# A change to a kernel

A Trainium2 kernel in raw Bass. Each change is traced through the code before it is run; then its result is given, and at the end why.

## The inputs

The reference program's inputs, by name, type and shape:

~~~text
L0_attn_x: float32 [16, 512, 128]
L0_attn_qkv_w: float32 [384, 128]
L0_attn_qkv_b: float32 [384]
L0_attn_proj_w: float32 [128, 128]
L0_attn_proj_b: float32 [128]
L0_ffn_router_w: float32 [160, 128]
L0_ffn_expert_bias: float32 [160]
L0_ffn_w_gate: float32 [160, 64, 128]
L0_ffn_w_down: float32 [160, 128, 64]
L0_ffn_w_gate_shared: float32 [64, 128]
L0_ffn_w_down_shared: float32 [128, 64]
L0_c: float32 [16, 128]
L0_wmod: float32 [128, 768]
~~~

## The kernel

This version passes the check below. Parts that the changes do not touch are left out, as marked.

~~~python
from contextlib import ExitStack
import concourse.bass as bass
import concourse.mybir as mybir
from concourse.alu_op_type import AluOpType as ALU
F32, BF16, I32, U32 = mybir.dt.float32, mybir.dt.bfloat16, mybir.dt.int32, mybir.dt.uint32
ACT = mybir.ActivationFunctionType
AX = mybir.AxisListType
P = 128
NB, S, D = 16, 512, 128
NT = S // P
H, HD = 16, 8
NE, TOPK, INTER = 160, 8, 64
NPAGE = NE + NB * S * TOPK // P
# ... lines 14 to 29 left out
class Events:
    def __init__(self, sem, names):
        self.sem, self.names, self.k = sem, names, 0
    def done(self, ins, name):
        assert self.names[self.k % len(self.names)] == name, (name, self.names[self.k % len(self.names)])
        self.k += 1
        ins.then_inc(self.sem, 1)
    def wait(self, eng, name, n):
        wait(eng, self.sem, n * len(self.names) + self.names.index(name) + 1)
def wait(eng, sem, value):
    if not isinstance(value, int) or value > 0:
        eng.wait_ge(sem, value)
    if not isinstance(value, int) and eng.engine == mybir.EngineType.SP:
        apart(eng)
def apart(eng):
    eng.nop(nofuse=True)
def merge(*streams):
    timed = []
    for order, (steps, start, end, *lag) in enumerate(streams):
        share = (end - start) / len(steps)
        for k, step in enumerate(steps):
            for j, (name, f) in enumerate(step.items()):
                at = start + share * (k + 0.5 + j * (lag[0] if lag else 0.9) / max(len(step) - 1, 1))
                timed.append((at, order, k, j, {name: f}))
# ... lines 54 to 58 left out
def build(nc, x, wts, bvec, brow, wexp, wds, const, constb, out):
    with ExitStack() as ctx:
        def sb(name, shape, dt=F32):
            return ctx.enter_context(nc.sbuf_tensor(name, shape, dt))
        def sem(name):
            return ctx.enter_context(nc.semaphore(name))
# ... lines 65 to 70 left out
        nw = wts.shape[1]
        w_all = sb("w_all", [P, nw])
        col = {}
        at = 0
        for name, width in (("wq", D), ("wqr", D), ("wk", D), ("wkr", D), ("wv", D), ("wp", D), ("rw", NE),
                            ("wmod", 6 * D), ("cT", NB), ("wgs", INTER), ("bq", 1), ("bqr", 1), ("bk", 1),
                            ("bkr", 1), ("bp", 1)):
            col[name] = w_all[:, at:at + width]
            at += width
        assert at == nw
# ... lines 81 to 112 left out
        stat = sb("stat", [P, NT, 6])
        mv = sb("mv", [P, NT, 2])
        var = sb("var", [P, NT])
        rstd = sb("rstd", [P, NT])
        xn = sb("xn", [P, NT, D])
        hT = sb("hT", [P, S])
        rot_a = sb("rot_a", [P, S])
        rot_b = sb("rot_b", [P, S])
        full = sb("full", [P, S])
        rest = sb("rest", [P, S])
        part = {"q": sb("q_part", [P, 3, S], BF16), "k": sb("k_part", [P, 3, S], BF16)}
        rmax = sb("rmax", [P, 2, 8, NT])
        rmax_rest = sb("rmax_rest", [P, 64])
        rmax_part = sb("rmax_part", [P, 3, 64], BF16)
        rmax_T = sb("rmax_T", [64, 3 * P], BF16)
        oT = sb("oT", [P, 2, S])
        rden = sb("rden", [P, NT, 4])
        onorm = sb("onorm", [P, NT, D])
        on_att = sb("on_att", [P, 2, S])
        onT, att = on_att[:, 0, :], on_att[:, 1, :]
        stat2 = sb("stat2", [P, NT, 6])
        mv2 = sb("mv2", [P, NT, 2])
        var2 = sb("var2", [P, NT])
        rstd2 = sb("rstd2", [P, NT])
        xn2 = sb("xn2", [P, NT, D])
        h2T = sb("h2T", [P, S])
        h2 = sb("h2", [P, NT, D])
        logit = sb("logit", [P, NT, NE])
        free_rows = sb("free_rows", [P, GRP, D])
# ... lines 142 to 147 stand in the diff
        pos_s = sb("pos_s", [P, NT * TOPK], U32)
        pos_all = sb("pos_all", [P, NB, NT * TOPK], U32)
        wts_all = sb("wts_all", [P, NB, NT * TOPK])
        step_p = sb("step_p", [P, 2, NE])
        place = xn2[:, :, :].rearrange("p t d -> p (t d)")[:, 0:2 * NE].rearrange("p (t k) -> p t k", k=NE)
        junk = on_att[:, :, :].rearrange("p a t -> p (a t)").bitcast(BF16)[:, 0:TOPK * NE] \
            .rearrange("p (k e) -> p k e", k=TOPK)
        page_bc = sb("page_bc", [P, 2, NE])
        rows = sb("rows", [1, 2, NE])
        filled = sb("filled", [1, NE], BF16)
        fill = sb("fill", [1, NE])
        total = sb("total", [1, NE])
        total_i = sb("total_i", [1, NE], I32)
        full_i = sb("full_i", [1, NE], I32)
        newp = sb("newp", [1, NE])
        endp = sb("endp", [1, NE])
        cur = sb("cur", [1, NE])
        curd = sb("curd", [1, NE])
        nextp = sb("nextp", [1, 1])
        bank = [ctx.enter_context(nc.psum_tensor(f"bank{i}", [P, 512], F32)) for i in range(8)]
        MX, ST, PV, MA, MB = bank[0:2], bank[2:5], bank[5], bank[6], bank[7]
        s_const, s_x, s_zero, s_set, s_zfill, s_rest = (
            sem(n) for n in ("s_const", "s_x", "s_zero", "s_set", "s_zfill", "s_rest"))
        s_modd, s_modp, s_moda = sem("s_modd"), sem("s_modp"), sem("s_moda")
        pre_d = Events(sem("pre_d"), ["stats", "aggr", "var", "xn", "q_a", "q_b", "q", "k_a", "k_b", "k", "v"])
        pre_g = Events(sem("pre_g"), ["rstd", "q_rest", "q_3", "k_rest", "k_3"])
        pre_a = Events(sem("pre_a"), ["hT", "q_1", "q_2", "k_1", "k_2"])
        pre_p = Events(sem("pre_p"), ["T", "q_a", "q_b", "k_a", "k_b", "v"])
        s_store = {"q": sem("s_store_q"), "k": sem("s_store_k")}
        s_mxp, s_mxd = sem("s_mxp"), sem("s_mxd")
        fin_d = Events(sem("fin_d"), ["m1", "rest", "m2", "m3"])
        s_finp, s_fina, s_mstore = sem("s_finp"), sem("s_fina"), sem("s_mstore")
        s_ldm = [sem(f"s_ldm{c}") for c in range(4)]
        s_lde = [sem(f"s_lde{c}") for c in range(4)]
        s_exp, s_exa = sem("s_exp"), sem("s_exa")
# ... lines 183 to 194 stand in the diff
        SETDONE = 9
        def plain_rows(e, n):
            for d, src in ((qd, zerob), (kd, oneb)):
                e.dma_start(d[bass.ds(n, 1), :, MAXROW:64].rearrange("o a r (g t) -> (r g) (o a) t", t=S),
                            src[:, :].rearrange("p (o t) -> p o t", o=1).broadcast_to([P, 2, S])).then_inc(s_rest, 16)
        setup = [
            {"sp": lambda e: [
                e.dma_start(xr[:, 0:NT, :], x[0].rearrange("(t p) d -> p t d", p=P)).then_inc(s_x, 16),
                e.dma_start(w_all[:, :], wts).then_inc(s_const, 16),
                e.dma_start(c_all[:, :], const).then_inc(s_const, 16),
                e.dma_start(cb_all[:, :], constb).then_inc(s_const, 16),
                e.dma_start(bv_bc[:, :], bvec.partition_broadcast(P)).then_inc(s_const, 16),
                e.dma_start(eb_row[:, :], brow).then_inc(s_const, 16),
                e.dma_start(wds_sb[:, :], wds).then_inc(s_const, 16),
                e.wait_ge(s_set, 2),
                plain_rows(e, 0),
                e.wait_ge(s_x, 16),
                e.dma_start(xr[:, NT:2 * NT, :], x[1].rearrange("(t p) d -> p t d", p=P)).then_inc(s_x, 16)]},
            {"pool": lambda e: [
                e.memset(v_ext[:, :, :, :], 0.0).then_inc(s_zero, 1),
                e.wait_ge(s_zero, 1),
                e.memset(v_ext[:, :, :, HD:HD + 1], 1.0).then_inc(s_zero, 1)],
             "dve": lambda e: [
                e.memset(zerob[:, :], 0.0).then_inc(s_set, 1),
                e.memset(oneb[:, :], 1.0).then_inc(s_set, 1),
                e.memset(mhalf[:, :], -0.5).then_inc(s_set, 1),
                e.memset(ones_row[:, :], 1.0).then_inc(s_set, 1),
                e.memset(zero_row[:, :], 0.0).then_inc(s_set, 1),
                e.memset(fill[:, :], 0.0).then_inc(s_set, 1),
# ... lines 224 to 229 left out
            {"dve": lambda e: [e.wait_ge(s_moda, 1),
                               e.tensor_scalar(sig_c[:, :], sig_c[:, :], 1.0, None, ALU.add).then_inc(s_modd, 1),
# ... lines 232 to 234 left out
                               e.tensor_tensor(silu_c[:, :], sig_c[:, :], col["cT"], ALU.mult).then_inc(s_modd, 1)]},
# ... lines 236 to 238 left out
            {"dve": lambda e: [
# ... lines 240 to 242 left out
                e.tensor_scalar(gsign[:, :, :], mod[:, 2::3, :], 0.0, 2.0, ALU.is_ge, ALU.mult).then_inc(s_modd, 1),
                e.tensor_scalar(gneg[:, :, :], mod[:, 2::3, :], -1.0, 0.25, ALU.mult, ALU.max).then_inc(s_modd, 1),
# ... lines 245 to 247 left out
                e.scalar_tensor_tensor(out=mod[:, 2::3, :], in0=gsign[:, :, :], scalar=-1.0, in1=gabs[:, :, :],
                                       op0=ALU.add, op1=ALU.mult).then_inc(s_modd, 1),
                e.tensor_scalar(mod[:, 1::3, :], mod[:, 1::3, :], 1.0, None, ALU.add).then_inc(s_modd, 1),
                e.wait_ge(s_modd, 9),
                e.tensor_scalar(ga_bp[:, :], mod[:, 2, :], col["bp"], None, ALU.mult).then_inc(s_modd, 1)]},
        ]
        MODDONE = 10
        def xtile(n, t):
            return xr[:, bass.ds(n * NT + t, 1), :].rearrange("p o d -> p (o d)")
        def seq(n):
            return xr[:, bass.ds(n * NT, NT), :]
        def mcol(j, n):
            return mod[:, j, bass.ds(n, 1)]
# ... lines 261 to 265 left out
        Z0 = (NE // GRP + S * TOPK // P // GRP) // ZG
        ZN = S * TOPK // P // GRP // ZG
        def clear(e, z):
            dst = pages[bass.ds(z * (ZG * GRP * P), ZG * GRP * P), :].rearrange("(b p r) c -> p b (r c)", b=ZG, p=P)
            src = free_rows[:, :, :].rearrange("p (o r) c -> p o (r c)", o=1).broadcast_to([P, ZG, GRP * D])
# ... lines 271 to 275 left out
        def pre(n):
            steps = []
            def ln(e):
# ... lines 279 to 281 left out
                apart(e)
                for t in range(NT):
                    last = e.bn_stats(stat[:, t, :], xtile(n, t))
                pre_d.done(last, "stats")
                pre_d.wait(e, "stats", n)
                apart(e)
                for t in range(NT):
                    last = e.bn_aggr(mv[:, t, :], stat[:, t, :])
                pre_d.done(last, "aggr")
                pre_d.wait(e, "aggr", n)
                pre_d.done(e.tensor_scalar(var[:, :], mv[:, :, 1], EPS, None, ALU.add), "var")
            def rs(e):
                pre_d.wait(e, "var", n)
                if isinstance(n, int) and n == 0:
                    e.wait_ge(s_set, 3)
                pre_g.done(e.tensor_tensor(rstd[:, :], var[:, :], mhalf[:, :], ALU.pow), "rstd")
            steps.append({"dve": ln, "pool": rs})
            def norm(e):
                pre_g.wait(e, "rstd", n)
                pre_p.wait(e, "T", n - 1)
                for t in range(NT):
                    last = e.tensor_scalar(xn[:, t, :], xtile(n, t), mv[:, t, 0:1], rstd[:, t:t + 1],
                                           ALU.subtract, ALU.mult)
                pre_d.done(last, "xn")
            def tr(e):
                pre_d.wait(e, "xn", n)
# ... lines 308 to 310 left out
                for t in range(NT):
                    last = e.transpose(MA[:, t * P:(t + 1) * P], xn[:, t, :], ident)
# ... lines 313 to 318 left out
            for w, prev in (("q", None), ("k", "q")):
# ... lines 320 to 325 left out
                def rope_a(e, w=w):
# ... lines 327 to 329 left out
                    pre_d.done(e.scalar_tensor_tensor(out=rot_a[:, :], in0=MA[:, :], scalar=col["b" + w], in1=cosT,
                                                      op0=ALU.add, op1=ALU.mult), w + "_a")
# ... lines 332 to 334 left out
                def rope_b(e, w=w):
                    pre_p.wait(e, w + "_b", n)
                    pre_d.done(e.scalar_tensor_tensor(out=rot_b[:, :], in0=MA[:, :], scalar=col["b" + w + "r"],
                                                      in1=sinT, op0=ALU.add, op1=ALU.mult), w + "_b")
                def turned(e, w=w):
                    pre_d.wait(e, w + "_b", n)
                    pre_g.wait(e, "k_rest" if w == "q" else "q_rest", n - 1 if w == "q" else n)
                    pre_d.done(e.tensor_tensor(full[:, :], rot_a[:, :], rot_b[:, :], ALU.add), w)
# ... lines 343 to 358 left out
                def store(e, w=w):
                    pre_g.wait(e, w + "_3", n)
                    stacks = (qd if w == "q" else kd)[bass.ds(n, 1)].rearrange("o a r (g t) -> (o a) r g t", t=S)
                    for first, parts in (Q_RUNS if w == "q" else K_RUNS):
                        m = len(parts)
                        for par in range(2):
                            dst = stacks[par, first * 8:(first + m) * 8].rearrange("(s r) g t -> (r g) s t", s=m)
                            src = part[w][par * 64:(par + 1) * 64, parts[0]:parts[0] + (1 if w == "q" else m), :]
                            e.dma_start(dst, src.broadcast_to([64, m, S]) if w == "q" and m > 1 else src) \
# ... lines 368 to 379 left out
            def v_keep(e):
                pre_p.wait(e, "v", n)
                pre_d.done(e.tensor_tensor(
                    vh[:, bass.ds(n, 1), :].rearrange("p o (t d) -> p (o t) d", d=D),
                    MA[:, :].rearrange("p (t d) -> p t d", d=D),
                    bv_bc[:, :].rearrange("p (o d) -> p o d", o=1).broadcast_to([P, NT, D]), ALU.add), "v")
# ... lines 386 to 405 left out
        def max_unit(n, g):
# ... lines 407 to 423 left out
            def reduce(e):
# ... lines 425 to 427 left out
                apart(e)
                for h, i, c0 in pieces:
                    last = e.tensor_tensor_reduce(
                        out=masked[:, g % 2, c0:c0 + (i + 1) * P], in0=MX[g % 2][:, c0:c0 + (i + 1) * P],
                        in1=mask_w[:, S - (i + 1) * P:S], scale=1.0, scalar=NEG, op0=ALU.add, op1=ALU.max,
# ... lines 433 to 435 left out
        def max_end(n):
            def split(e):
                flat = rmax[:, :, :, :].rearrange("p a h i -> p (a h i)")
                e.wait_ge(s_mxd, (n + 1) * 4 * UNITS)
                wait(e, s_finp, n)
                fin_d.done(e.tensor_scalar(rmax_part[:, 0, :], flat, -1.0, None, ALU.mult), "m1")
                fin_d.wait(e, "m1", n)
                fin_d.done(e.scalar_tensor_tensor(out=rmax_rest[:, :], in0=flat, scalar=-1.0,
                                                  in1=rmax_part[:, 0, :], op0=ALU.mult, op1=ALU.subtract), "rest")
# ... lines 445 to 450 left out
            def turn(e):
                fin_d.wait(e, "m3", n)
                apart(e)
# ... lines 454 to 456 left out
            def keep(e):
# ... lines 458 to 460 left out
            def store(e):
                wait(e, s_fina, n + 1)
                for par in range(2):
                    dst = qd[bass.ds(n, 1), par].rearrange("o r t -> (o r) t")[MAXROW:MAXROW + 3, :]
# ... lines 465 to 467 left out
            return {"dve": split, "pe": turn, "act": keep, "sp": store}
        def stack(d, n, c):
            return d[bass.ds(n, 1)].rearrange("o a r t -> (o a r) t")[:, 2 * c * S:(2 * c + 2) * S]
# ... lines 471 to 481 left out
        def exp_unit(n, g):
# ... lines 483 to 495 left out
            def hide(e, pick, at, width):
# ... lines 497 to 500 left out
                over = late[rows_, at:at + width]
                if m == 2:
                    over = over.rearrange("p (m q) -> p m q", m=1).broadcast_to([P // 2, 2, width])
# ... lines 504 to 528 left out
        def attend(n):
            def pv(c):
                def vx(e):
# ... lines 532 to 535 left out
                    e.activation(v_ext[:, :, 4 * c:4 * c + 4, 0:HD],
                                 vh[:, bass.ds(n, 1), :].rearrange("p o (t h d) -> p (o t) h d", t=NT, d=HD)
# ... lines 538 to 559 left out
                def norm(e):
# ... lines 561 to 567 left out
                    e.tensor_tensor(onorm[:, :, 32 * c:32 * c + 32].rearrange("p t (g d) -> p t g d", g=4),
                                    heads[:, :, :, 0:HD],
                                    rden[:, :, :].rearrange("p t (g o) -> p t g o", o=1)
                                    .broadcast_to([P, NT, 4, HD]), ALU.mult).then_inc(s_on, 1)
# ... lines 572 to 591 left out
                        todo.extend(pv(c))
            while todo_m or todo_e:
                gm, ge = [], []
                if todo_m and (not both or len(todo_m) > 4 * UNITS - LEAD):
                    gm, todo_m = todo_m[:2], todo_m[2:]
                elif todo_m:
                    gm, todo_m, ge, todo_e = todo_m[:1], todo_m[1:], todo_e[:1], todo_e[1:]
                else:
                    ge, todo_e = todo_e[:2], todo_e[2:]
                units_m, units_e = [max_unit(nm, g) for g in gm], [exp_unit(ne, g) for g in ge]
                step = {"pe": pair(*units_m, *units_e)}
                if units_m:
                    step["dve"] = lambda e, us=units_m: [u[3](e) for u in us]
                if units_e:
                    step["act"] = lambda e, us=units_e: [u[3](e) for u in us]
                steps.append(step)
                m_loads(gm)
                e_after(ge)
                if gm and not todo_m:
                    steps.append(max_end(nm))
                    steps.extend(exp_loads(nm, (0,)))
            return steps + todo + (exp_loads(nm, (1,)) if nm is not None else [])
        def scatter(e, n, t, k):
            if t == 0 and k == 0:
                post_d.wait(e, "pos_s", n)
                post_a.wait(e, "h2", n)
                wait(e, s_zfill, 16 * (Z0 + ZN * n))
                apart(e)
            e.indirect_dma_start(
# ... lines 621 to 626 stand in the diff
            def on_turn(e):
                e.wait_ge(s_on, 4 * (n + 1))
                A_.wait(e, "h2", n - 1)
                for t in range(NT):
                    last = e.transpose(MB[:, t * P:(t + 1) * P], onorm[:, t, :], ident)
# ... lines 632 to 638 stand in the diff
                A_.wait(e, "onT", n)
                P_.done(e.matmul(MB[:, :], col["wp"], onT, start=True, stop=True), "proj")
            def gate(e):
                P_.wait(e, "proj", n)
                A_.done(e.activation(att, MB[:, :], ACT.Identity, bias=ga_bp[:, bass.ds(n, 1)],
                                     scale=mcol(2, n)), "att")
            steps.append({"pe": proj, "act": gate})
            def att_turn(e):
                A_.wait(e, "att", n)
                for t in range(NT):
                    last = e.transpose(MB[:, t * P:(t + 1) * P], att[:, t * P:(t + 1) * P], ident)
                P_.done(last, "attT")
            def residual(e):
                P_.wait(e, "attT", n)
                D_.done(e.tensor_tensor(seq(n), seq(n), MB[:, :].rearrange("p (t d) -> p t d", d=D), ALU.add), "x1")
            def measure(e):
                D_.wait(e, "x1", n)
                apart(e)
                for t in range(NT):
                    last = e.bn_stats(stat2[:, t, :], xtile(n, t))
                D_.done(last, "stats")
                D_.wait(e, "stats", n)
                apart(e)
                for t in range(NT):
                    last = e.bn_aggr(mv2[:, t, :], stat2[:, t, :])
                D_.done(last, "aggr")
                D_.wait(e, "aggr", n)
                D_.done(e.tensor_scalar(var2[:, :], mv2[:, :, 1], EPS, None, ALU.add), "var")
            def rs(e):
                D_.wait(e, "var", n)
                G_.done(e.tensor_tensor(rstd2[:, :], var2[:, :], mhalf[:, :], ALU.pow), "rstd")
            steps += [{"pe": att_turn, "dve": residual}, {"dve": measure, "pool": rs}]
            def norm(e):
                G_.wait(e, "rstd", n)
                for t in range(NT):
                    last = e.tensor_scalar(xn2[:, t, :], xtile(n, t), mv2[:, t, 0:1], rstd2[:, t:t + 1],
                                           ALU.subtract, ALU.mult)
                D_.done(last, "xn")
            def turn(e):
                D_.wait(e, "xn", n)
                for t in range(NT):
                    last = e.transpose(MB[:, t * P:(t + 1) * P], xn2[:, t, :], ident)
                P_.done(last, "h2T")
            def modulate(e):
                P_.wait(e, "h2T", n)
                A_.done(e.activation(h2T[:, :], MB[:, :], ACT.Identity, bias=mcol(3, n), scale=mcol(4, n)), "h2T")
                wait(e, s_vx, 4 * (n + 1))
                A_.done(e.activation(vh[:, bass.ds(n, 1), :].rearrange("p o t -> p (o t)"), MB[:, :],
                                     ACT.Identity, bias=mcol(3, n), scale=mcol(4, n)), "h2T_keep")
            steps.append({"dve": norm, "pe": turn, "act": modulate})
            for half in range(2):
                def route(e, half=half):
                    A_.wait(e, "h2T_keep" if half == 0 else "log0", n)
                    for k in range(2):
                        t = 2 * half + k
                        e.matmul(MB[:, k * NE:(k + 1) * NE], ones_row[:, :], eb_row[:, :], start=True, stop=False)
                        last = e.matmul(MB[:, k * NE:(k + 1) * NE], h2T[:, t * P:(t + 1) * P], col["rw"],
                                        start=False, stop=True)
                    P_.done(last, f"log{half}")
                def route_keep(e, half=half):
                    P_.wait(e, f"log{half}", n)
                    if half == 0:
                        D_.wait(e, "cut", n - 1)
                    A_.done(e.activation(logit[:, 2 * half:2 * half + 2, :],
                                         MB[:, 0:2 * NE].rearrange("p (t k) -> p t k", k=NE), ACT.Identity),
                            f"log{half}")
                steps.append({"pe": route, "act": route_keep})
            def top(e):
                A_.wait(e, "log1", n)
                apart(e)
# ... lines 709 to 717 stand in the diff
            def choose(e):
                D_.wait(e, "cut", n)
                P_.wait(e, "z1", n - 1)
                D_.done(e.tensor_scalar(chosen[:, :, :], logit_cut[:, :, :], NEG, None, ALU.is_equal), "chosen")
            def count(e):
                D_.wait(e, "chosen", n)
# ... lines 724 to 733 stand in the diff
                D_.done(e.tensor_scalar(sg[:, :, :], sg[:, :, :], 1.0, None, ALU.add), "w1")
                D_.wait(e, "w1", n)
                D_.done(e.reciprocal(sg[:, :, :], sg[:, :, :]), "w2")
                D_.wait(e, "w2", n)
                D_.done(e.tensor_reduce(sg_sum[:, :], sg[:, :, :], AX.X, ALU.add), "w3")
                D_.wait(e, "w3", n)
                D_.done(e.tensor_scalar(sg_sum[:, :], sg_sum[:, :], 1e-9, None, ALU.add), "w4")
                D_.wait(e, "w4", n)
                D_.done(e.reciprocal(sg_sum[:, :], sg_sum[:, :]), "w5")
            steps.append({"act": sig, "dve": weigh})
            paging = (
                ("total", lambda e: e.tensor_tensor(total[:, :], fill[:, :], MB[0:1, 0:NE], ALU.add)),
                ("total_i", lambda e: e.tensor_scalar(total_i[:, :], total[:, :], float(P - 1), None, ALU.add)),
                ("full_i", lambda e: e.tensor_scalar(full_i[:, :], total_i[:, :], 7, None, ALU.logical_shift_right)),
                ("newp", lambda e: e.tensor_scalar(newp[:, :], full_i[:, :], -1.0, 0.0, ALU.add, ALU.max)),
                ("endp", lambda e: e.tensor_tensor_scan(endp[:, :], newp[:, :], zero_row[:, :], nextp[:, :],
                                                        ALU.add, ALU.add)),
                ("curd0", lambda e: e.tensor_tensor(curd[:, :], endp[:, :], newp[:, :], ALU.subtract)),
                ("jump0", lambda e: e.tensor_tensor(rows[:, 0, :], curd[:, :], cur[:, :], ALU.subtract)),
                ("jump", lambda e: e.tensor_scalar(rows[:, 0, :], rows[:, 0, :], float(P), -float(P), ALU.mult, ALU.add)),
                ("openrow", lambda e: e.tensor_scalar(rows[:, 1, :], cur[:, :], float(P), float(P), ALU.mult, ALU.add)),
                ("filled", lambda e: e.tensor_scalar(filled[:, :], fill[:, :], -float(P), None, ALU.add)),
                ("fill", lambda e: e.scalar_tensor_tensor(out=fill[:, :], in0=newp[:, :], scalar=-float(P),
                                                          in1=total[:, :], op0=ALU.mult, op1=ALU.add)),
                ("curd1", lambda e: e.scalar_tensor_tensor(out=curd[:, :], in0=endp[:, :], scalar=-1.0, in1=cur[:, :],
                                                           op0=ALU.add, op1=ALU.subtract)),
                ("curd2", lambda e: e.scalar_tensor_tensor(out=curd[:, :], in0=newp[:, :], scalar=0.0, in1=curd[:, :],
                                                           op0=ALU.is_gt, op1=ALU.mult)),
                ("cur", lambda e: e.tensor_tensor(cur[:, :], cur[:, :], curd[:, :], ALU.add)),
# ... lines 763 to 777 left out
                                 start=True, stop=True), "bc")
            def spread_keep(e):
                P_.wait(e, "bc", n)
                D_.wait(e, "place1", n - 1)
                A_.done(e.activation(page_bc[:, :, :].rearrange("p a k -> p (a k)"), MB[:, 0:2 * NE],
                                     ACT.Identity), "bc")
            def ends_store(e):
                D_.wait(e, "endp", n)
                e.dma_start(ends_d[:, bass.ds(n * NE, NE)], endp[:, :]).then_inc(s_ends, 16)
            for k in range(0, len(paging), 3):
                steps.append({"dve": lambda e, k=k: [page_op(e, kk) for kk in range(k, min(k + 3, len(paging)))]})
            steps.append({"pe": spread, "act": spread_keep, "sp": ends_store})
            for half in range(2):
                def rank(e, half=half):
                    if half == 0:
                        A_.wait(e, "bc", n)
                    else:
                        D_.wait(e, "zs0", n)
                    for k in range(2):
                        dst = MB[:, k * NE:(k + 1) * NE]
                        e.matmul(dst, onesb[0:1, :], filled[:, :], start=True, stop=False)
                        for t in range(2 * half + k):
                            e.matmul(dst, onesb, chosen[:, t, :], start=False, stop=False)
                        last = e.matmul(dst, upper, chosen[:, 2 * half + k, :], start=False, stop=True)
                    P_.done(last, f"z{half}")
                def where(e, half=half):
                    z = MB[:, 0:2 * NE].rearrange("p (t k) -> p t k", k=NE)
                    wide = [page_bc[:, a:a + 1, :].broadcast_to([P, 2, NE]) for a in range(2)]
                    P_.wait(e, f"z{half}", n)
                    A_.wait(e, "bc", n)
# ... lines 808 to 814 stand in the diff
                def pick(e, half=half):
                    D_.wait(e, f"place{half}", n)
                    apart(e)
                    for k in range(2):
# ... lines 819 to 825 stand in the diff
                    last = e.transpose(MB[:, t * P:(t + 1) * P], h2T[:, t * P:(t + 1) * P], ident)
                P_.done(last, "h2")
            def back_keep(e):
                P_.wait(e, "h2", n)
                wait(e, s_scat, 16 * NT * TOPK * n)
                A_.done(e.activation(h2[:, :, :], MB[:, :].rearrange("p (t d) -> p t d", d=D), ACT.Identity), "h2")
            steps.append({"pe": back, "act": back_keep})
            def keep(e):
                D_.wait(e, "pos1", n)
                wait(e, s_scat, 16 * NT * TOPK * n)
# ... lines 836 to 846 stand in the diff
        def turn_a(i, ex_=True, pre_=True, mx_=True, post_=True, scat_=True):
            streams = []
            if ex_ or mx_:
                streams.append((core(i if ex_ else None, i + 1 if mx_ else None), 0.0, 0.97, 0.95))
            if ex_:
                streams.append((exp_loads(i, (2,)), 0.27, 0.27))
                streams.append((exp_loads(i, (3,)), 0.52, 0.52))
            if isinstance(i, int) and i <= 0:
                streams.append((first_clears()[(0, 1, 5)[i + 2]:(1, 5, Z0)[i + 2]], 0.2, 0.9))
                if i > -2:
                    streams.append((x_loads(2, 4) if i == -1 else x_loads(4, 9) + x_loads(9, NB), 0.1, 0.6))
            else:
                streams.append((clears(i), 0.3, 0.7))
            if pre_ and not (isinstance(i, int) and i == -2):
                streams.append(([{"sp": lambda e: plain_rows(e, i + 2)}], 0.05, 0.05))
            if pre_:
                streams.append((pre(i + 2), 0.0, 0.85))
                streams.append((max_loads(i + 2, (0, 1)), 0.93, 0.96))
            if post_:
                streams.append((post(i - 1), 0.0, 0.97))
            if scat_:
                streams.append((scatters(i - 2), 0.0, 0.8))
            return merge(*streams)
        small = sb("small", [P, 4, PCOL])
        tab = qm[0:1, :, :, :].rearrange("p a h t -> p (a h t)").bitcast(I32)[:, 0:PCOL * P]
        table_i = sb("table_i", [P, PCOL], I32)
        arena = prob[:, :, :].rearrange("p a b -> p (a b)")
        ends_bc = arena[:, 0:NB * NE]
        ends_junk = arena[:, NB * NE:4 * NB * NE].bitcast(BF16).rearrange("p (c e) -> p c e", c=PCOL)
        w_in = arena[:, 0:4 * GRP * WROW].rearrange("p (g j w) -> p g j w", g=4, j=GRP)
# ... lines 877 to 883 left out
        y8 = vh[:, :, :].rearrange("p n t -> p (n t)").rearrange("p (i k d) -> p i k d", i=TILES, k=TOPK)
        o_sb = oT[:, :, :].rearrange("p a t -> p (a t)").rearrange("p (i d) -> p i d", d=D)
        s_wl = [sem(f"s_wl{g}") for g in range(4)]
        s_xl = [sem(f"s_xl{g}") for g in range(4)]
        s_ys = [sem(f"s_ys{g}") for g in range(4)]
        s_T, s_XT, s_G, s_H, s_Y, s_YD, s_YA = (sem(n) for n in ("s_T", "s_XT", "s_G", "s_H", "s_Y", "s_YD", "s_YA"))
        LAST = NB - 1
        table = [
# ... lines 892 to 895 left out
            {"dve": lambda e: [
                e.wait_ge(s_tab, 16),
                post_d.wait(e, "wts", LAST),
                [e.tensor_scalar(ends_junk[:, c, :], ends_bc, page_no[:, c:c + 1], 0.0, ALU.is_le, ALU.add,
                                 accum_out=small[:, 0, c:c + 1]) for c in range(PCOL)],
                [e.tensor_scalar(junk[:, c, 0:NB], ends_bc.rearrange("p (n k) -> p n k", k=NE)[:, :, NE - 1],
                                 page_no[:, c:c + 1], 0.0, ALU.is_le, ALU.add,
                                 accum_out=small[:, 1, c:c + 1]) for c in range(PCOL)][-1].then_inc(s_tabd, 1),
                e.wait_ge(s_tabd, 1),
                e.scalar_tensor_tensor(out=small[:, 2, :], in0=small[:, 1, :], scalar=-float(NE), in1=small[:, 0, :],
                                       op0=ALU.mult, op1=ALU.add).then_inc(s_tabd, 1),
# ... lines 907 to 910 left out
                e.tensor_tensor(small[:, 0, :], small[:, 0, :], small[:, 3, :], ALU.mult).then_inc(s_tabd, 1),
                e.wait_ge(s_tabd, 5),
                e.tensor_tensor(small[:, 0, :], small[:, 0, :], small[:, 2, :], ALU.add).then_inc(s_tabd, 1),
                e.wait_ge(s_tabd, 6),
                e.tensor_scalar(table_i[:, :], small[:, 0, :], float(P), float((NE - 1) * P), ALU.mult, ALU.min)
# ... lines 916 to 924 left out
        s_gbd, s_gbp, s_gba = (sem(n) for n in ("s_gbd", "s_gbp", "s_gba"))
        s_shu, s_sha, s_shd, s_shg, s_shx = (sem(n) for n in ("s_shu", "s_sha", "s_shd", "s_shg", "s_shx"))
        ones_sq = xn[:, 0, :]
        diag4 = xn2[:, :, :]
        def gate_step(q):
            def dg(e):
                if q == 0:
                    pre_p.wait(e, "v", LAST)
# ... lines 933 to 935 left out
                for a in range(4):
                    last = e.tensor_scalar(diag4[:, a, :], ident, mod[:, 5, 4 * q + a:4 * q + a + 1], None, ALU.mult)
                last.then_inc(s_gbd, 1)
            def mm(e):
                if q == 0:
                    post_a.wait(e, "h2", LAST)
# ... lines 942 to 956 left out
        def shared():
            steps = []
            for n in range(NB):
# ... lines 960 to 976 left out
                def add(e, n=n, b=b):
# ... lines 978 to 981 left out
                    e.tensor_tensor(sh_tmp[b].rearrange("p (t d) -> p t d", d=D),
                                    bank[2 * b + 1][:, :].rearrange("p (t d) -> p t d", d=D),
                                    gb_bc[:, n:n + 1, :].broadcast_to([P, NT, D]), ALU.mult).then_inc(s_shg, 1)
                    e.wait_ge(s_shg, n + 1)
                    e.tensor_tensor(seq(n), seq(n), sh_tmp[b].rearrange("p (t d) -> p t d", d=D), ALU.add) \
                     .then_inc(s_shx, 1)
                steps.append({"pe": up, "act": act})
                steps.append({"pe": down, "dve": add})
            return [steps[0]] + [st for n in range(1, NB) for st in (steps[2 * n], steps[2 * n - 1])] + [steps[-1]]
        TX, GT, YP = bank[0:2], bank[2:4], [bank[4:6], bank[6:8]]
        def b_rows(d, G):
            return d[bass.ds(G * GRP * P, GRP * P), :].rearrange("(j p) d -> p j d", p=P)
        def b_load(e, k):
            _, wrow = nc.values_load_multi_w_load_instructions(
                tab[0:1, bass.ds(k * 4 * GRP, 4 * GRP)], engines=[mybir.EngineType.SP],
                min_val=0, max_val=(NE - 1) * P,
                skip_runtime_bounds_check_because="every entry is a count, at least 0, and cut at the last expert")
            def weights(g):
                for j in range(GRP):
                    e.dma_start(w_in[:, g, j, :], wexp[bass.ds(wrow[g * GRP + j], P), :]).then_inc(s_wl[g], 16)
            def rows_in(g):
                e.dma_start(x_in[:, g, :, :], b_rows(pages, 4 * k + g)).then_inc(s_xl[g], 16)
            if isinstance(k, int) and k == 0:
                for g in range(4):
                    weights(g)
                e.wait_ge(s_scat, 16 * NT * TOPK * NB)
# ... lines 1008 to 1015 left out
        def y_store(e, k, g):
# ... lines 1017 to 1019 left out
            apart(e)
            e.dma_start(b_rows(results, G), y_sb[:, g, :, :]).then_inc(s_ys[g], 16)
        def b_steps(k, which):
            steps = []
            for g in which:
# ... lines 1025 to 1036 left out
                def gate(e, G=G - 1, g=(g - 1) % 4, loads=k + 1 if g >= 1 else k):
# ... lines 1038 to 1040 left out
                    for j in range(GRP):
                        half = 64 * (j % 2)
                        last = e.matmul(GT[g % 2][half:half + 64, (j // 2) * P:(j // 2 + 1) * P],
# ... lines 1044 to 1050 left out
                def down(e, G=G - 2, g=(g - 2) % 4):
# ... lines 1052 to 1054 left out
                    for j in range(GRP):
                        half = 64 * (j % 2)
                        last = e.matmul(YP[g % 2][j % 2][:, (j // 2) * D:(j // 2 + 1) * D],
                                        h_g[g % 2][half:half + 64, (j // 2) * P:(j // 2 + 1) * P],
                                        w_in[half:half + 64, g, j, INTER:WROW], start=True, stop=True)
# ... lines 1060 to 1086 left out
        s_gt = [sem(f"s_gt{i}") for i in range(TILES)]
        s_o = [sem(f"s_o{i}") for i in range(TILES)]
        sum_d = Events(sem("sum_d"), ["mul", "sum", "gate", "fin"])
        def gathers(e, n):
# ... lines 1091 to 1093 left out
            for t in range(NT):
                i, T = (n * NT + t) % TILES, n * NT + t
                sum_d.wait(e, "sum", T - TILES)
                for k in range(TOPK):
                    e.indirect_dma_start(
                        out=y8[:, i, k, :], out_offset=None, in_=results[0:ready * 4 * GRP * P, :],
                        in_offset=bass.IndirectOffsetOnAxis(ap=pos_all[:, n, t * TOPK + k:t * TOPK + k + 1], axis=0),
                    ).then_inc(s_gt[i], 16)
        def combine(e, m, i):
            n, t, T = 2 * m + i // 4, i % 4, TILES * m + i
            weights = wts_all[:, bass.ds(n, 1), t * TOPK:(t + 1) * TOPK].rearrange("p o (k c) -> p (o k) c", c=1)
            e.wait_ge(s_gt[i], 16 * TOPK * (m + 1))
            sum_d.done(e.tensor_tensor(y8[:, i, :, :], y8[:, i, :, :], weights.broadcast_to([P, TOPK, D]), ALU.mult), "mul")
            sum_d.wait(e, "mul", T)
            wait(e, s_o[i], 16 * m)
            sum_d.done(e.tensor_reduce(o_sb[:, i, :], y8[:, i, :, :].rearrange("p k d -> p d k"), AX.X, ALU.add), "sum")
            sum_d.wait(e, "sum", T)
            sum_d.done(e.tensor_tensor(o_sb[:, i, :], o_sb[:, i, :],
                                       gb_bc[:, bass.ds(n, 1), :].rearrange("p o d -> p (o d)"), ALU.mult), "gate")
            sum_d.wait(e, "gate", T)
            sum_d.done(e.tensor_tensor(o_sb[:, i, :], o_sb[:, i, :], xtile(n, t), ALU.add), "fin")
        def put(e, m, i):
            sum_d.wait(e, "fin", TILES * m + i)
            e.dma_start(out[bass.ds(2 * m + i // 4, 1), (i % 4) * P:(i % 4 + 1) * P, :].rearrange("o p d -> p (o d)"),
                        o_sb[:, i, :]).then_inc(s_o[i], 16)
        def body(e, name, m):
            ks = [LONE + BPT * m + q for q in range(BPT)]
            if name == "sp":
                for q, k in enumerate(ks):
                    if not isinstance(m, int):
                        if q == 0:
                            put(e, m - 1, q)
                        put(e, m - 1, q + 1)
                    b_load(e, k)
            if name in ("pe", "act", "dve"):
                steps = [st for k in ks for st in b_steps(k, range(4))]
                for at, step in enumerate(steps):
                    run(name, e, [step])
                    if name == "dve" and at % 7 in (3, 6):
                        combine(e, m, 2 * (at // 7) + (at % 7 == 6))
        def experts(e, name):
            if name == "sp":
                for k in range(2):
# ... lines 1137 to 1142 stand in the diff
                with e.Fori(2, LONE) as k:
                    run(name, e, b_steps(k, range(4)))
            if name == "pool":
                e.wait_ge(s_shd, NB)
                for n in range(NB):
                    gathers(e, n)
            else:
                body(e, name, 0)
                with e.Fori(1, BODIES) as m:
                    body(e, name, m)
            if name == "sp":
                for g in range(4):
                    y_store(e, NGRP // 4 - 1, g)
                for i in range(TILES):
                    put(e, BODIES - 1, i)
                with e.Fori(BODIES, NB // 2) as m:
                    for i in range(TILES):
                        put(e, m, i)
                for i in range(TILES):
                    e.wait_ge(s_o[i], 16 * NB // 2)
            if name in ("pe", "dve", "act"):
                run(name, e, b_steps(NGRP // 4, range(2)))
            if name == "dve":
                with e.Fori(BODIES, NB // 2) as m:
                    for i in range(TILES):
                        combine(e, m, i)
        def program(name):
            def f(e):
                run(name, e, setup)
# ... lines 1172 to 1192 left out
def kernel(L0_attn_x, L0_attn_qkv_w, L0_attn_qkv_b, L0_attn_proj_w, L0_attn_proj_b, L0_ffn_router_w,
# ... lines 1194 to 1206 left out
    wts = np.concatenate([
# ... lines 1208 to 1225 left out
    arrays = {"x": a(L0_attn_x), "wts": wts, "bvec": bv, "brow": a(L0_ffn_expert_bias)[None, :],
# ... lines 1227 to 1234 left out
~~~

## The check

Each version is built for the chip and then run in the instruction-level simulator with its race detector on. The run must end, and the outputs must be finite and agree with the reference within bounds. A version can fail by a data race, a semaphore race, a deadlock, NaN or inf, wrong values, a read of memory that it has not written, or a refusal by the build. The simulator fills memory that was never written with NaN and refuses most reads of bytes that still belong to an earlier tile.

## Change 1, to the kernel above

~~~diff
--- before.py
+++ after.py
@@ -142,6 +142,9 @@
         logit_cut = on_att[:, :, :].rearrange("p a t -> p (a t)")[:, 0:NT * NE].rearrange("p (t k) -> p t k", k=NE)
         chosen = sb("chosen", [P, NT, NE], BF16)
         v8 = sb("v8", [P, NT, TOPK])
+        i8 = sb("i8", [P, NT, TOPK], U32)
+        j8 = sb("j8", [P, NT, TOPK], U32)
+        hit = sb("hit", [P, NT, TOPK, TOPK])
         pos8 = sb("pos8", [P, NT, TOPK])
         sg = sb("sg", [P, NT, TOPK])
         sg_sum = sb("sg_sum", [P, NT])
@@ -183,12 +186,12 @@
         s_pv, s_ov, s_ot, s_rd, s_on, s_vx = (sem(n) for n in ("s_pv", "s_ov", "s_ot", "s_rd", "s_on", "s_vx"))
         post_p = Events(sem("post_p"), ["onT", "proj", "attT", "h2T", "log0", "log1", "cnt", "bc", "z0", "z1", "h2"])
         post_a = Events(sem("post_a"), ["onT", "att", "h2T", "h2T_keep", "log0", "log1", "sig", "bc", "h2"])
-        post_d = Events(sem("post_d"), ["x1", "stats", "aggr", "var", "xn", "v8", "cut", "chosen",
+        post_d = Events(sem("post_d"), ["x1", "stats", "aggr", "var", "xn", "v8", "i8", "cut", "chosen",
                                         "w1", "w2", "w3", "w4", "w5", "total", "total_i", "full_i", "newp", "endp",
                                         "curd0", "jump0", "jump", "openrow", "filled", "fill", "curd1", "curd2", "cur", "nextp",
-                                        "step0", "zs0", "place0", "pos0", "step1", "zs1", "place1", "pos1",
-                                        "pos_s", "pos_all", "wts"])
-        post_g = Events(sem("post_g"), ["rstd"])
+                                        "step0", "zs0", "place0", "pos0", "at0", "step1", "zs1", "place1", "pos1", "at1",
+                                        "pos_s", "pos_all", "wts", "same"])
+        post_g = Events(sem("post_g"), ["rstd", "hit", "four", "two", "wts"])
         s_scat = sem("s_scat")
         s_ends = sem("s_ends")
         s_tab, s_tabd, s_tabp = sem("s_tab"), sem("s_tabd"), sem("s_tabp")
@@ -621,6 +624,10 @@
                 out=pages, in_=h2[:, t, :], in_offset=None,
                 out_offset=bass.IndirectOffsetOnAxis(ap=pos_s[:, t * TOPK + k:t * TOPK + k + 1], axis=0),
             ).then_inc(s_scat, 16)
+        def over_rank(a):
+            return a[:, :, :].rearrange("p t (k o) -> p t k o", o=1).broadcast_to([P, NT, TOPK, TOPK])
+        def over_place(a):
+            return a[:, :, :].rearrange("p t (o k) -> p t o k", o=1).broadcast_to([P, NT, TOPK, TOPK])
         def post(n):
             steps = []
             P_, A_, D_, G_ = post_p, post_a, post_d, post_g
@@ -632,7 +639,7 @@
                 P_.done(last, "onT")
             def on_keep(e):
                 P_.wait(e, "onT", n)
-                D_.wait(e, "pos1", n - 1)
+                D_.wait(e, "at1", n - 1)
                 A_.done(e.activation(onT, MB[:, :], ACT.Identity), "onT")
             steps.append({"pe": on_turn, "act": on_keep})
             def proj(e):
@@ -709,9 +716,13 @@
                 for t in range(NT):
                     last = e.max(v8[:, t, :], logit[:, t, :])
                 D_.done(last, "v8")
-            def cut(e):
+            def top_at(e):
                 D_.wait(e, "v8", n)
                 apart(e)
+                for t in range(NT):
+                    last = e.max_index(i8[:, t, :], v8[:, t, :], logit[:, t, :])
+                D_.done(last, "i8")
+            def cut(e):
                 for t in range(NT):
                     last = e.match_replace(logit_cut[:, t, :], v8[:, t, :], logit[:, t, :], NEG)
                 D_.done(last, "cut")
@@ -724,10 +735,10 @@
                 for t in range(NT):
                     last = e.matmul(MB[0:1, 0:NE], onesb[:, 0:1], chosen[:, t, :], start=(t == 0), stop=(t == NT - 1))
                 P_.done(last, "cnt")
-            steps += [{"dve": top}, {"dve": cut}, {"dve": choose, "pe": count}]
+            steps += [{"dve": top}, {"dve": top_at}, {"dve": cut}, {"dve": choose, "pe": count}]
             def sig(e):
                 D_.wait(e, "v8", n)
-                D_.wait(e, "wts", n - 1)
+                G_.wait(e, "hit", n - 1)
                 A_.done(e.activation(sg[:, :, :], v8[:, :, :], ACT.Exp, scale=-1.0), "sig")
             def weigh(e):
                 A_.wait(e, "sig", n)
@@ -808,7 +819,7 @@
                     D_.done(e.scalar_tensor_tensor(out=step_p[:, :, :], in0=z, scalar=TAKEN, in1=wide[0],
                                                    op0=ALU.is_ge, op1=ALU.mult), f"step{half}")
                     if half == 1:
-                        D_.wait(e, "pos0", n)
+                        D_.wait(e, "at0", n)
                     D_.done(e.tensor_tensor(place[:, :, :], z, wide[1], ALU.add), f"zs{half}")
                     D_.wait(e, f"zs{half}", n)
                     D_.done(e.tensor_tensor(place[:, :, :], place[:, :, :], step_p[:, :, :], ALU.add), f"place{half}")
@@ -819,7 +830,14 @@
                         last = e.max(pos8[:, 2 * half + k, :], place[:, k, :])
                     D_.done(last, f"pos{half}")
                 steps.append({"pe": rank, "dve": where})
+                def pick_at(e, half=half):
+                    D_.wait(e, f"pos{half}", n)
+                    apart(e)
+                    for k in range(2):
+                        last = e.max_index(j8[:, 2 * half + k, :], pos8[:, 2 * half + k, :], place[:, k, :])
+                    D_.done(last, f"at{half}")
                 steps.append({"dve": pick})
+                steps.append({"dve": pick_at})
             def back(e):
                 D_.wait(e, "zs1", n)
                 for t in range(NT):
@@ -836,11 +854,24 @@
                 D_.done(e.tensor_scalar(pos_s[:, :], pos8[:, :, :].rearrange("p t k -> p (t k)"), -TAKEN, None, ALU.add), "pos_s")
                 D_.done(e.tensor_scalar(pos_all[:, bass.ds(n, 1), :].rearrange("p o k -> p (o k)"),
                                         pos8[:, :, :].rearrange("p t k -> p (t k)"), -TAKEN, None, ALU.add), "pos_all")
-                D_.done(e.scalar_tensor_tensor(
-                    out=wts_all[:, bass.ds(n, 1), :].rearrange("p o (t k) -> p (o t) k", k=TOPK), in0=sg[:, :, :], scalar=2.5,
+                D_.done(e.scalar_tensor_tensor(out=sg[:, :, :], in0=sg[:, :, :], scalar=2.5,
                     in1=sg_sum[:, :].rearrange("p (t o) -> p t o", o=1).broadcast_to([P, NT, TOPK]),
                     op0=ALU.mult, op1=ALU.mult), "wts")
-            steps.append({"dve": keep})
+                G_.wait(e, "hit", n - 1)
+                G_.wait(e, "wts", n - 1)
+                D_.done(e.tensor_tensor(hit[:, :, :, :], over_rank(j8), over_place(i8), ALU.is_equal), "same")
+            def same(e):
+                D_.wait(e, "same", n)
+                G_.done(e.tensor_tensor(hit[:, :, :, :], hit[:, :, :, :], over_place(sg), ALU.mult), "hit")
+                G_.wait(e, "hit", n)
+                flat = hit[:, :, :, :].rearrange("p t k r -> p (t k) r")
+                G_.done(e.tensor_tensor(flat[:, :, 0:4], flat[:, :, 0:4], flat[:, :, 4:8], ALU.add), "four")
+                G_.wait(e, "four", n)
+                G_.done(e.tensor_tensor(flat[:, :, 0:2], flat[:, :, 0:2], flat[:, :, 2:4], ALU.add), "two")
+                G_.wait(e, "two", n)
+                G_.done(e.tensor_tensor(wts_all[:, bass.ds(n, 1), :].rearrange("p o (k c) -> p (o k) c", c=1),
+                                        flat[:, :, 0:1], flat[:, :, 1:2], ALU.add), "wts")
+            steps.append({"dve": keep, "pool": same})
             return steps
         def scatters(n):
             return [{"pool": lambda e, t=t, k=k: scatter(e, n, t, k)} for t in range(NT) for k in range(TOPK)]
@@ -1137,6 +1168,8 @@
                     b_load(e, k)
                 with e.Fori(2, LONE) as k:
                     b_load(e, k)
+            if name == "dve":
+                post_g.wait(e, "wts", LAST)
             if name in ("pe", "dve", "act"):
                 for k in range(2):
                     run(name, e, b_steps(k, range(4)))
~~~

### Trace

1. Hunks in order.
- Hunk 1 adds SBUF `i8`, `j8` ([P,4,8] U32, 128 bytes per partition each) and `hit` ([P,4,8,8] F32, 1024 bytes).
- Hunk 2 extends `post_d` with "i8", "at0", "at1" and "same", and `post_g` from one name to five.
- Hunk 3 adds the broadcast views `over_rank` and `over_place`.
- Hunk 4 moves the wait in `on_keep` from "pos1" to "at1".
- Hunk 5 adds `top_at` (max_index into `i8`), and `cut` loses its own wait and `apart`.
- Hunk 6 puts `top_at` in the steps and makes `sig` wait for G "hit" instead of D "wts".
- Hunk 7 changes the WAR wait on `place` from "pos0" to "at0".
- Hunk 8 adds `pick_at` (max_index into `j8`) for each half.
- Hunk 9 writes the weights to `sg`, compares `j8` with `i8` into `hit` on DVE, and adds the Pool chain `same`.
- Hunk 10 makes DVE wait for G "wts" of LAST before the experts.

2. Event order. `Events.done` asserts the name sequence. DVE issues v8, i8, cut, chosen, then the w and paging names. Half 0 gives step0, zs0, place0, pos0, at0. Half 1 gives step1, zs1, place1, pos1, at1. Last come pos_s, pos_all, wts, same. This is exactly the new list. Pool gives rstd, hit, four, two, wts, also a match. All printed waits use the list length, so they rescale.

3. First trips of the G waits. For n = 0, "hit" of -1 is -5+1+1 = -3 and "wts" of -1 is -5+3+1 = -1 (index of "wts" is 4, so -5+4+1 = 0). The names are rstd 0, hit 1, four 2, two 3, wts 4; the correct values are -3 and 0. Both are skipped by `value > 0`. For n = 1 they are 2 and 5; for n = 15 they are 72 and 75. LAST "wts" is 80, which is 16 posts of 5 increments.

4. Is the match arithmetic right? `hit[t,k,r]` is `j8[t,k] == i8[t,r]`. `i8` is the expert index of the r-th score and `j8` that of the k-th place. Multiplying by `sg[t,r]` and adding over r gives the weight belonging to `pos8[t,k]`. The fold is 8 to 4 to 2 to 1. Indices are below 160, exact in fp32 by the Trainium skill's VectorE page. The views have three free dims and start at partition 0, so nothing there looks illegal. The Pool operands are all SBUF.

5. Does `cut` without its wait read unfinished `v8`? `top_at` runs before it on DVE and does `D_.wait(e, "v8", n)`, so v8 is complete before either. `cut` writes `logit_cut`, which neither max_index operand overlaps. For `logit`, the next ACT write waits for "cut" of n-1, a higher count than "i8". Closed.

6. `place` under `pick_at`: half 0 reads it, and half 1 overwrites it after `D_.wait(e, "at0", n)`. The next `xn2` write follows G "rstd" of n+1, which follows D "var" of n+1, later than "at1" of n. Closed.

7. `sg`: DVE "wts" writes it in place after a wait on "pos1", which is beyond w5 and w3. Pool reads it after D "same", which counts past "wts". ACT rewrites it after G "hit" of n-1, the Pool reader. Closed.

8. `hit`: DVE rewrites it after G "wts" of n-1, the last reader of `flat`. The Pool chain waits between each dependent pair. Closed.

9. Pool deadlock? `same` stands at the tail of post(i-1). Scatters(i-2) end at 0.8 and pre at 0.85, so Pool has issued these before it blocks on D "same". `keep` needs `s_scat` at 16*NT*TOPK*n, from those scatters, plus G events of the prior post. No cycle appears in the printed lines.

10. `j8` at its first cross-use. The writer for tiles 2 and 3 is `last = e.max_index(j8[:, 2 * half + k, :], ...)` with half = 1, signalling `D_.done(last, "at1")`. The reader is `e.tensor_tensor(hit[:, :, :, :], over_rank(j8), over_place(i8), ALU.is_equal)` in `keep`. Which wait stands between them? `keep` opens with `D_.wait(e, "pos1", n)`. In the list "at1" is one count after "pos1", so that wait is met before either half-1 max_index has finished. The waits after it are `s_scat` for n, G "hit" of n-1 and G "wts" of n-1, all about the previous sequence. None reaches "at1" of n.

11. Could another engine carry the order? `back` on PE waits only for "zs1". `back_keep` waits for P "h2" and `s_scat`. `on_keep` waits for "at1" but of n-1. The printed lines give no path from "at1" of n to "same" of n.

12. Does DVE program order suffice? The Trainium skill's VectorE page says the DRAIN does not make a same-engine read-after-write safe and that a semaphore is wanted. It also reports that one intervening DVE op removed the stale read as measured; here pos_s, pos_all and wts intervene. So the silicon value may well be right. The check, however, is about an access pair that nothing orders. The code treats same-engine pairs as needing a wait: "stats" before `bn_aggr`, "w1" to "w4", each `sum_d` link, and even the WAR on `place`. The tiles of half 0 are covered, since "pos1" counts past "at0"; `i8` is covered too. Only `j8[:, 2:4, :]` is open, in every n from 0 on.

13. Remaining places. `pos8` tiles 2 and 3 are read by pos_s after "pos1", which does cover their writer. `pick_at` waits for its own "pos". `wts_all` is read by `combine` after the DVE wait for G "wts" of LAST, value 80. Growth in SBUF is 1280 bytes per partition; the total cannot be formed from the printed lines.

14. Weighing. Arithmetic, counts and cross-engine handoffs hold. The one open pair is the DVE write of `j8` signalled as "at1" and the DVE read in "same", guarded only by "pos1". It arises at the first post and on every schedule. The forecast is a data race on `j8`; the doubt is whether the detector accepts the three intervening DVE operations as order.

Verdict before the run: it fails with a data race (chance of passing: 21 in 100).

### Result

The version failed with a data race.

~~~text
RaceCondition: Single-core race (core 0)
READ(j8) without proper synchronization with prior op WRITE(j8) which is DVE instruction #569, but this READ is only synchronized with DVE instructions through #567.
Prior Instruction I-11052 : DVE MaxIndex out=[dt.uint32@j8_set+16:[[32, 128], [1, 8]]] in=[dt.float32@pos8_set+16:[[32, 128], [1, 8]], dt.float32@xn2_set:[[512, 128], [1, 160]]] 
Current Instruction I-11058 : DVE TensorTensor out=[dt.float32@hit_set:[[256, 128], [1, 256]]] in=[dt.uint32@j8_set:[[32, 128], [1, 32], [0, 8]], dt.uint32@i8_set:[[32, 128], [8, 4], [0, 8], [1, 8]]] op=AluOpType.is_equal  update:S[post_d]++1
~~~

## Trying a fix

Steps 10 and 12 found this fault: DVE #569, a `MaxIndex` into `j8` from `pos8_set+16` (tile 2 or 3), is read by I-11058, while DVE is synchronized only through #567. `keep` must wait for "at1"; moving its opening wait also keeps "pos1" covered.

~~~diff
--- before.py
+++ after.py
@@ -850,5 +850,5 @@
             steps.append({"pe": back, "act": back_keep})
             def keep(e):
-                D_.wait(e, "pos1", n)
+                D_.wait(e, "at1", n)
                 wait(e, s_scat, 16 * NT * TOPK * n)
                 D_.done(e.tensor_scalar(pos_s[:, :], pos8[:, :, :].rearrange("p t k -> p (t k)"), -TAKEN, None, ALU.add), "pos_s")
~~~

"at1" is signalled by the last half-1 `max_index`, and its count exceeds those of "pos1" and "at0", so every tile of `j8` and `pos8` is complete before `keep` reads it. The signal comes earlier on the same engine in `pick_at`, so no cycle arises, and no event or byte is added. The remaining risk is a second fault in the Pool chain or in the left-out lines, which the early stop hid; a pass is likely. Chance of passing: 86 in 100.

The patched version passed the check.

The run confirms that the moved wait orders the `j8` reads and that no second fault shows; the patched version was not run on a chip. The patch cures the fault with a real completion wait. The operations "pos_s", "pos_all" and "wts" do not read `j8`, and they now also wait for the half-1 `max_index`. A wait for "at1" added just before "same" would order the same read without that.

## Why change 1 failed

The deciding rule, from the message, is that a read must be synchronized with the write even on one engine. The Trainium skill's VectorE page says the DRAIN does not make such a read safe. Before the change `keep` read nothing newer than `pos8`, which "pos1" covers.

The chip was not run. That page measured, for other instruction pairs, the stale read gone with one intervening DVE op. Here three intervene, so a stale `j8` on a chip is neither shown nor excluded.

The trace in hindsight. The forecast was right. Step 10 decided it by setting the `j8` writer's event beside the reader's wait; step 11 excluded a route through another engine, and step 12 narrowed the open bytes to tiles 2 and 3. Step 3 first wrote -1 for "wts" of -1, then corrected it to 0 on the spot. Step 9 places Pool work in time through `merge`, whose tail is left out; the pass of the patched version bears out its finding of no deadlock. The result settles the doubt of steps 12 and 14: the three intervening DVE operations do not count as order for the detector. It does not settle the chip.

To carry over. When a change adds a producer with its own event after an existing one, check that each reader of the new buffer is ordered after the new event, for example by a wait for it or for a later count, also on the same DVE queue; the older event one count earlier does not cover it.
